# A change to a kernel

A Trainium2 kernel in raw Bass. Each change is traced through the code before it is run; then its result is given, and at the end why.

## The inputs

The reference program's inputs, by name, type and shape:

~~~text
x: float32 [8, 100, 512]
ctx_1024: float32 [8, 722, 512]
L0_attn_Wi: float32 [512, 512]
L0_attn_bi: float32 [512]
L0_attn_Wg: float32 [512, 512]
L0_attn_bg: float32 [512]
L0_attn_Wo: float32 [512, 512]
L0_attn_bo: float32 [512]
L0_xattn_gamma_media: float32 [512]
L0_xattn_beta_media: float32 [512]
L0_xattn_gamma_lat: float32 [512]
L0_xattn_beta_lat: float32 [512]
L0_xattn_Wq: float32 [512, 1024]
L0_xattn_bq: float32 [1024]
L0_xattn_Wkv: float32 [512, 2048]
L0_xattn_bkv: float32 [2048]
L0_xattn_Wo: float32 [1024, 512]
L0_xattn_bo: float32 [512]
L0_ffn_Wr: float32 [512, 8]
L0_ffn_br: float32 [8]
L0_ffn_W1: float32 [8, 512, 2048]
L0_ffn_W2: float32 [8, 2048, 512]
~~~

## The kernel

This version passes the check below. Parts that the changes do not touch are left out, as marked.

~~~python
from contextlib import ExitStack
import numpy as np
import concourse.bass as bass
from concourse import mybir
from concourse.alu_op_type import AluOpType as ALU
F32 = mybir.dt.float32
F32R = mybir.dt.float32r
I32 = mybir.dt.int32
ACT = mybir.ActivationFunctionType
AX = mybir.AxisListType.X
B, T, D = 8, 100, 512
MEDIA = 722
HEADS, DH = 8, 128
INNER = HEADS * DH
FFN, E = 2048, 8
P = 128
ND = D // P
NTOK = B * T
EPS = 1e-5
HALF = 4
HT = HALF * T
MC = -(-MEDIA // P)
KC = MC + 1
# ... lines 24 to 28 left out
DUP = P // 2
assert 0 < LAT0 < T and KLAST <= DUP
SH = [412, KEYS - 412]
ROWS = HEADS * T
RT = -(-ROWS // P)
RLAST = ROWS - (RT - 1) * P
GROUPS = [[0, 1], [2, 3], [4, 5, 6]]
GW = 2 * P + RLAST
TILE = 128
# ... lines 38 to 44 stand in the diff
NREC = 2 + E
def rows_of(tile):
    return RLAST if tile == RT - 1 else P
# ... lines 48 to 58 left out
        self.eng, self.sem, self.n, self.turn, self.per = eng, sem, 0, None, 0
    def add(self, ins):
        ins.then_inc(self.sem, 1)
        self.n += 1
        return ins
    def join(self):
        v = self.n if self.turn is None else self.turn * self.per + self.n
        self.eng.wait_ge(self.sem, v)
    def enter(self, turn, per):
        self.turn, self.per, self.start = turn, per, self.n
# ... lines 69 to 73 left out
        self.n, self.turn = self.start, None
class Ring:
    def __init__(self, banks, read, begin):
        self.banks, self.read, self.begin, self.n, self.turn, self.per = banks, read, begin, 0, 0, 0
    def at(self, turn, per, first):
        assert per % 2 == 0
        self.turn, self.per, self.n = turn, per, first
# ... lines 81 to 91 left out
class Memory:
    def __init__(self, nc):
        self.nc = nc
        self.at = -(-nc.sbuf_base // 64) * 64
        self.end = nc.sbuf_usable_end
        self.placed = []
    def __call__(self, name, shape, dtype=F32):
        size = int(np.prod(shape[1:])) * 4
        t = self.nc.alloc_sbuf_tensor_at(name, shape, dtype, offset=self.at)
        self.placed.append((t, self.at))
# ... lines 102 to 109 stand in the diff
    ctx = ExitStack()
    def sem(name):
        return ctx.enter_context(nc.semaphore(name))
    bank = [ctx.enter_context(nc.psum_tensor(f"bank{k}", [P, 512], F32)) for k in range(8)]
    def dram(name, shape, dtype=F32):
# ... lines 115 to 121 stand in the diff
    phalf = mem("phalf", [P, 16])
    gm = mem("gm", [P, D])
    bm = mem("bm", [P, D])
    bv = mem("bv", [P, HEADS])
    bk = mem("bk", [P, HEADS])
# ... lines 127 to 140 left out
    iota = mem("iota", [P, P])
# ... lines 142 to 151 stand in the diff
    xt_l = mem("xt_l", [P, ND, KEYS + 2], F32R)
    qt_h = mem("qt_h", [P, ND, ROWS + RLAST], F32R)
    qt_l = mem("qt_l", [P, ND, ROWS - RLAST], F32R)
    pr = [mem(f"pr{k}", [P, KPAD]) for k in range(3)]
# ... lines 156 to 162 stand in the diff
    x3b = mem("x3b", [P, D])
    x3t = mem("x3t", [P, ND, T])
    cqn = mem("cqn", [P, RT])
# ... lines 166 to 170 left out
    smx = mem("smx", [P, 6])
# ... lines 172 to 183 stand in the diff
    hs_l = mem.over(hs, "hs_l", [P, ND, NTOK], F32R)
    boa = mem.over(hs_h, "boa", [P, D])
# ... lines 186 to 214 stand in the diff
        wsl.append(mem(f"wsl{k}", [P, 4, FC], F32R))
    after = mem.at
    mem.at = raw_at
# ... lines 218 to 222 left out
    mem.at = after
# ... lines 224 to 248 left out
    s_x = [sem(f"s_xin{b}") for b in range(B)]
    s_w3 = [sem(f"s_w3_{k}") for k in range(3)]
    s_id, s_wk = sem("s_id"), sem("s_wk")
    s_wil = sem("s_wil")
    s_ca, s_wq, s_wb, s_cc, s_zout = sem("s_ca"), sem("s_wq"), sem("s_wb"), sem("s_cc"), sem("s_zout")
# ... lines 254 to 260 stand in the diff
    s_qout = [sem("s_qout0"), sem("s_qout1")]
    s_apart = sem("s_apart")
    s_rawz, s_lat = sem("s_rawz"), sem("s_lat")
# ... lines 264 to 275 stand in the diff
        "s_lm", "s_gate", "s_oh", "s_rk", "s_ohv", "s_tp", "s_idx", "s_ctl"))
    s_w = [sem(f"s_w{k}") for k in range(4)]
    s_wh, s_wl, s_vused = sem("s_wh"), sem("s_wl"), sem("s_vused")
    s_gat, s_gfree, s_x3g, s_xtp, s_xth, s_xtl = (sem(n) for n in (
        "s_gat", "s_gfree", "s_x3g", "s_xtp", "s_xth", "s_xtl"))
    s_hp, s_gelu, s_htp, s_hth, s_htl, s_yp, s_yo, s_out, s_yofree = (sem(n) for n in (
# ... lines 282 to 293 stand in the diff
    for what, k in plan:
        if what in ("T+", "Q+", "S+", "N+", "PT+"):
# ... lines 296 to 306 stand in the diff
        return Ring(tbank, s_tread, 0), Ring(zbank, s_zread, 1)
    def batches(eng, body, chain=None, per=0):
        with eng.Fori(0, B - 1) as b:
# ... lines 310 to 316 left out
        for what, k in events:
# ... lines 318 to 325 left out
    norms = [("A", 0), ("A", 1), ("B", 0), ("B", 1), ("C", 0), ("C", 1)] + [("H", b) for b in range(HALF)]
    norms += [("A", 2), ("A", 3), ("B", 2), ("B", 3), ("C", 2), ("C", 3)]
# ... lines 328 to 333 stand in the diff
    pieces = [(1, 0), (1, 1), (1, 2), (2, 0), (1, 3), (2, 1), (2, 2), (2, 3)]
    piece_of = {p: n for n, p in enumerate(pieces)}
    NW = len(pieces)
    last_expert = E - 1
    def slots(eng, body, chain=None, per=0):
        eng.wait_ge(s_ctl, 1)
# ... lines 340 to 345 left out
        def expert(e):
            at = (lambda r: ctl[0:1, r, e:e + 1]) if isinstance(e, int) else (lambda r: ctl[0:1, r, bass.ds(e, 1)])
# ... lines 348 to 363 left out
    def split_products(pe, dest, pairs, start, stop):
        n = len(pairs)
        for k, ((lh, ll), (rh, rl)) in enumerate(pairs):
            pe.matmul(dest, lh, rh, start=start and k == 0, stop=False)
            pe.matmul(dest, lh, rl, start=False, stop=False)
            last = pe.matmul(dest, ll, rh, start=False, stop=stop and k == n - 1)
        return last
    with ctx:
        block = ctx.enter_context(nc.Block())
# ... lines 373 to 379 stand in the diff
                             allow_slow_non_contiguous=True).then_inc(s_cq, 16)
                sp.dma_start(cqn[0:RLAST, RT - 1:RT], d_c[b, m:ROWS].rearrange("(p o) -> p o", o=1)).then_inc(s_cq, 16)
            for b in range(B):
# ... lines 383 to 389 stand in the diff
            for k, name in enumerate(("WiT", "WgT", "WoT")):
                sp.dma_start(w3[k][:], a[name].rearrange("(c p) n -> p c n", p=P)).then_inc(s_w3[k], 16)
# ... lines 392 to 394 left out
            def load_latents(b):
                sp.dma_start(raw[MLAST:P, MC - 1, :], d_ln[b, 0:LAT0, :]).then_inc(s_lat, 16)
# ... lines 397 to 405 left out
            loads_c = [(desc[:], a["desc"]), (eid[:], a["eid"]), (tokv[0:T, :], a["tokv"]),
                       (before[:], a["before"]), (ones[:], a["ones"]), (ones8[:], a["ones"][:, 0:E]),
                       (inner[:], a["inner"]), (sizes[:], a["sizes"]),
                       (iota[:], a["iota"]), (brb[:], bc(a["br"], E)), (bv[:], a["bv"]),
                       (wr[:], a["Wr"].rearrange("(c p) e -> p c e", p=P))]
# ... lines 411 to 442 stand in the diff
            sp.dma_start(d_tok[NTOK:NTOK + 1, :], x2b[0:1, :]).then_inc(s_zout, 16)
            sp.dma_start(x1b[0:T, :], d_x1[0]).then_inc(s_x1l, 16)
            sp.wait_ge(s_zout, 16)
            sp.sem_inc(s_x2out, 16)
            def batch(b, events):
                more = ("T+", 0) in events
                if more:
# ... lines 450 to 461 stand in the diff
                sp.wait_ge(s_x2, b + 1)
                sp.dma_start(d_tok[bass.ds(b * T, T), :], x2b[0:T, :]).then_inc(s_x2out, 16)
                if more:
                    sp.dma_start(x1b[0:T, :], d_x1[b + 1]).then_inc(s_x1l, 16)
# ... lines 466 to 477 left out
        def _(pool):
# ... lines 479 to 509 left out
            for b in range(B):
                pool.wait_ge(s_xha, b + 1)
                pool.tensor_tensor(xin[0:T, b, :], xin[0:T, b, :], boa[0:T, :], ALU.add).then_inc(s_xr, 1)
# ... lines 513 to 516 left out
            norm_rows(0)
# ... lines 518 to 526 stand in the diff
                ch.add(pool.tensor_scalar(rsx[0:T, 1:2], rsx[0:T, 0:1], EPS, 0.0, ALU.add, ALU.add))
# ... lines 528 to 530 left out
                pool.sem_inc(s_rsx, 1)
            def run(b, events):
                for what, k in events:
                    if what == "R" and k == 0:
                        router_std(b)
                    elif what == "X":
                        pool.wait_ge(s_xnh, b * KC + k + 1)
                        if k < KC - 1:
                            pool.tensor_tensor(xn_l[:, k, :], raw[:, k, :], xn_h[:, k, :].bitcast(F32), ALU.subtract
                                               ).then_inc(s_xnl, 1)
                        else:
                            part = (slice(DUP, P), k, slice(None))
                            pool.wait_ge(s_xnl, b * KC + k)
                            pool.tensor_tensor(xn_l[part], raw[part], xn_l[part].bitcast(F32), ALU.subtract
                                               ).then_inc(s_xnl, 1)
# ... lines 546 to 552 stand in the diff
            batches(pool, lambda b, events: steps(run, b, events), ch, POOL_B)
            router_std(B)
            pool.wait_ge(s_idx, 1)
            pool.wait_ge(s_x2out, 16 * (B + 1))
            pool.sem_inc(s_yofree, 1)
# ... lines 558 to 582 left out
        def _(pe):
# ... lines 584 to 606 left out
            for b, chunks in ([(0, [0, 1, 2]), (1, [0, 1, 2]), (0, [3]), (1, [3])]
# ... lines 608 to 613 left out
                cols = slice(b * T, (b + 1) * T)
# ... lines 615 to 620 left out
            def latents(half):
                for bb in range(HALF):
                    b = half * HALF + bb
                    pe.wait_ge(s_lnr, b + 1)
                    if b >= 2:
                        pe.wait_ge(s_tel, b - 1)
                    for c in range(ND):
                        last = pe.transpose(tbank[b % 2][:, c * T:(c + 1) * T], xh[0:T, b, c * P:(c + 1) * P],
# ... lines 629 to 660 stand in the diff
            def apart():
                pe.sem_inc(s_apart, 1)
            def run(b, events):
                for what, k in events:
                    if what == "T":
# ... lines 666 to 669 left out
                        t, _, _ = tb.take()
                        r = tcols(k)[1]
                        if r < P:
                            apart()
# ... lines 674 to 696 stand in the diff
                        for half in range(2):
                            cols = slice(at, at + SH[half])
# ... lines 699 to 712 left out
                    elif what == "PT":
                        pe.wait_ge(s_p, b * RT + k + 1)
                        r = rows_of(k)
                        for chunks in (range(0, 4), range(4, KC)):
                            tb.free(pe)
                            t, _, _ = tb.take()
# ... lines 719 to 830 left out
        def _(act):
# ... lines 832 to 843 left out
            for e in range(ND):
                if e >= 2:
                    act.wait_ge(s_hsc, e - 1)
                for w, dst in enumerate((ug, gg)):
                    for half in range(2):
                        act.wait_ge(s_ugp, n + 1)
                        act.activation(dst[e % 2][:, half * HT:(half + 1) * HT], bank[n % 4][:, 0:HT],
                                       (ACT.Identity, ACT.Sigmoid)[w], bias=ab[:, w, e:e + 1]).then_inc(s_ugs, 1)
# ... lines 852 to 854 left out
                    act.wait_ge(s_xr, B)
# ... lines 856 to 885 stand in the diff
            def run(b, events):
                for what, k in events:
                    if what == "T":
                        t, _, n = tb.take()
                        act.wait_ge(s_tb, n)
                        c0, w = tcols(k)
                        act.copy(xt_h[:, :, c0:c0 + w], t[:].rearrange("p (c n) -> p c n", c=ND)[:, :, 0:w]
                                 ).then_inc(s_hi, 1)
                    elif what == "X":
                        if k < KC - 1:
                            act.copy(xn_h[:, k, :], raw[:, k, :]).then_inc(s_xnh, 1)
                        else:
# ... lines 898 to 906 stand in the diff
                            act.copy(sl[half][0:RLAST, 0:SH[half]], s_pair[k % 2][half][RLAST:2 * RLAST, 0:SH[half]]
                                     ).then_inc(s_slc, 1)
                    elif what in "SE":
                        if k == 0:
                            act.wait_ge(s_padp, 1)
                        act.wait_ge(s_nb, b * RT + k + 1)
# ... lines 913 to 923 left out
                    elif what == "PT":
# ... lines 925 to 927 left out
                        for chunks in (range(0, 4), range(4, KC)):
                            t, _, u = tb.take()
# ... lines 930 to 983 left out
        def _(dve):
            ch = Chain(dve, s_dve)
            def stats(st, mv, src):
                ch.add(dve.bn_stats(st, src))
                ch.join()
                return ch.add(dve.bn_aggr(mv, st))
# ... lines 990 to 1000 stand in the diff
                    r = MLAST if c == MC - 1 else P
                    ch.add(dve.bn_aggr(mvr[0:r, c, :], str_[0:r, c, :]))
                tally(s_mvr)
            def rows_norm(turn):
                dve.wait_ge(s_rsr, turn + 1)
                for c in range(MC):
                    r = MLAST if c == MC - 1 else P
                    dve.tensor_scalar(raw[0:r, c, :], raw[0:r, c, :], mvr[0:r, c, 0:1], rsr[0:r, c:c + 1],
                                      ALU.subtract, ALU.mult).then_inc(s_apr, 1)
            def low(dst, src, high):
                return dve.tensor_tensor(dst, src, high.bitcast(F32), ALU.subtract)
# ... lines 1012 to 1014 left out
            def low_rows(b, n, src, done):
                dve.wait_ge(s_tha, n + 1)
                part = (slice(None), slice(None), slice(b * T, (b + 1) * T))
# ... lines 1018 to 1029 left out
            for b in range(B):
                dve.tensor_scalar(xh[0:T, b, :], xin[0:T, b, :], mva[0:T, 0, b, 0:1], rsa[0:T, 0, b:b + 1],
                                  ALU.subtract, ALU.mult).then_inc(s_xha, 1)
            for b in range(B):
# ... lines 1034 to 1041 stand in the diff
                ch.add(dve.tensor_scalar(og[:], g[:], -1.0, 1.0, ALU.mult, ALU.add))
                ch.join()
                ch.add(dve.tensor_tensor(u[:], u[:], og[:], ALU.mult))
                ch.add(dve.memset(g[:].rearrange("p (b t) -> p b t", b=B)[:, :, 0:1], 0.0))
                ch.join()
# ... lines 1047 to 1054 stand in the diff
                    for b in bs:
                        dve.wait_ge(s_op, b + 1)
# ... lines 1057 to 1059 left out
                        dve.sem_inc(s_x1, 1)
# ... lines 1061 to 1077 left out
                elif what == "C":
# ... lines 1079 to 1083 left out
                    for b in bs:
# ... lines 1085 to 1092 stand in the diff
            tb, zb = rings()
            hi = [0, 0]
            def high_part():
                hi[0] += 1
                dve.wait_ge(s_hi, hi[1] * HI_USES + hi[0])
# ... lines 1098 to 1100 left out
            def run(b, events):
                for what, k in events:
                    if what == "T":
                        t, read, _ = tb.take()
                        high_part()
                        c0, w = tcols(k)
# ... lines 1107 to 1124 stand in the diff
                    elif what == "S":
                        s0, s1 = s_pair[k % 2]
                        m = rows_of(k)
                        if k < RT - 1:
                            dve.wait_ge(s_s, b * RT + k + 1)
                        else:
                            for half in range(2):
                                dve.wait_ge(s_slc, b * 2 + half + 1)
                                part = (slice(0, RLAST), slice(0, SH[half]))
# ... lines 1134 to 1153 left out
                    elif what == "PT":
# ... lines 1155 to 1157 left out
                        for chunks in (range(0, 4), range(4, KC)):
                            t, read, _ = tb.take()
                            high_part()
                            n = len(chunks)
                            part = (slice(None), slice(chunks[0], chunks[0] + n), slice(col, col + r))
# ... lines 1163 to 1176 left out
                    elif what == "Y":
# ... lines 1178 to 1182 left out
                        dve.wait_ge(s_x1l, b * 16 + 16)
                        dve.wait_ge(s_x2out, b * 16 + 16)
                        ch.add(dve.tensor_tensor(x2b[0:T, :], z[0:T, :], x1b[0:T, :], ALU.add))
# ... lines 1186 to 1193 stand in the diff
                        dve.sem_inc(s_apart, 1)
# ... lines 1195 to 1206 left out
                    elif what == "R" and k == 3:
                        t, read, _ = router_bank[0]
# ... lines 1209 to 1214 left out
            def batch(b, events):
                tb.at(b, TB_USES, TB0)
                zb.at(b, ZB_USES, 0)
                hi[0], hi[1] = HI0, b
# ... lines 1219 to 1225 stand in the diff
            dve.wait_ge(s_lnout, 16 * B)
            ch.add(dve.memset(xn_h[DUP:P, KC - 1, :].bitcast(F32), 0.0))
# ... lines 1228 to 1344 left out
def kernel(**inputs):
# ... lines 1346 to 1349 left out
    arrays = {
# ... lines 1351 to 1358 left out
        "bk": t(src["L0_xattn_bkv"][:INNER].reshape(HEADS, P).T),
        "bv": t(src["L0_xattn_bkv"][INNER:].reshape(HEADS, P).T), "Wo_x": src["L0_xattn_Wo"], "bo_x": src["L0_xattn_bo"],
# ... lines 1361 to 1366 stand in the diff
        "before": np.triu(np.ones((P, P), np.float32), 1) - np.float32(1),
        "inner": np.broadcast_to((np.arange(B) > 0).astype(np.float32), (P, E, B)).copy(),
# ... lines 1369 to 1381 left out
~~~

## The check

Each version is built for the chip and then run in the instruction-level simulator with its race detector on. The run must end, and the outputs must be finite and agree with the reference within bounds. A version can fail by a data race, a semaphore race, a deadlock, NaN or inf, wrong values, a read of memory that it has not written, or a refusal by the build. The simulator fills memory that was never written with NaN and refuses most reads of bytes that still belong to an earlier tile.

## Change 1, to the kernel above

~~~diff
--- before.py
+++ after.py
@@ -38,7 +38,7 @@
 NOV = NTOK // TILE
 NSLOT = E + NOV + 2
 LAST_SLOT = E + NOV - 1
-N_CA, N_WB, N_CC = 9, 2, 12
+N_CA, N_WB, N_CC = 10, 2, 12
 POOL_B, DVE_B = 4 + 2 * MC, 58
 FC = 512
 NF = FFN // FC
@@ -102,8 +102,8 @@
         self.at += -(-size // 64) * 64
         assert self.at <= self.end, (name, self.at, self.end)
         return t
-    def over(self, other, name, shape, dtype=F32):
-        at = [at for t, at in self.placed if t is other][0]
+    def over(self, other, name, shape, dtype=F32, skip=0):
+        at = [at for t, at in self.placed if t is other][0] + skip * 4
         return self.nc.alloc_sbuf_tensor_at(name, shape, dtype, offset=at)
 def build(nc, a, out):
     mem = Memory(nc)
@@ -115,7 +115,7 @@
         return nc.dram_tensor(name, shape, dtype, kind="Internal").ap()
     d_ln = dram("scr_latents", (B, T, D))
     d_x1 = dram("scr_x1", (B, T, D))
-    d_q = dram("scr_q", (B, P, ROWS))
+    d_q = dram("scr_q", (B, P, HEADS * ND * T))
     d_c = dram("scr_c", (B, ROWS))
     d_tok = dram("scr_tokens", (NTOK + 1, D))
     ident = mem("ident", [P, P])
@@ -142,10 +142,11 @@
     before = mem("before", [P, P])
     ones = mem("ones", [P, P])
     base = mem.at
-    wk = mem("wk", [P, HEADS, D])
     wv = mem("wv", [P, ND, INNER])
     wo = mem("wo", [P, HEADS, D])
-    base_b = mem.at
+    qf = mem("qf", [P, HEADS, ND, T])
+    base_b = base + 6 * ND * D * 4
+    mem.at = base_b
     xn_h = mem("xn_h", [P, KC, D], F32R)
     xn_l = mem("xn_l", [P, KC, D], F32R)
     xt_h = mem("xt_h", [P, ND, KEYS + 2], F32R)
@@ -156,7 +157,6 @@
     pt_h = mem("pt_h", [P, KC, GW], F32R)
     pt_l = mem("pt_l", [P, KC, GW], F32R)
     zt = mem("zt", [P, ND, GW])
-    qb = mem("qb", [P, ROWS])
     ot = mem("ot", [P, ROWS])
     x1b = mem("x1b", [P, D])
     x2b = mem("x2b", [P, D])
@@ -172,12 +172,18 @@
     sl = [mem(f"sl{k}", [P, SH[k]]) for k in range(2)]
     rsm = mem("rsm", [P, 8])
     mem.at = base
-    w3 = [mem(f"w3_{k}", [P, ND, D]) for k in range(3)]
-    w3_h = [mem(f"w3_h{k}", [P, ND, D], F32R) for k in range(3)]
+    w3 = [mem(f"w3_{k}", [P, ND, D]) for k in range(2)]
+    w3_h = [mem(f"w3_h{k}", [P, ND, D], F32R) for k in range(2)]
+    w3.append(mem("w3_2", [P, ND, D]))
+    w3_h.append(mem("w3_h2", [P, ND, D], F32R))
     w3_l = [mem.over(w3[k], f"w3_l{k}", [P, ND, D], F32R) for k in range(3)]
-    crow = mem.over(w3_h[1], "crow", [P, HEADS, HALF, T])
-    mem.at = base_b
+    wk = mem.over(w3[0], "wk", [P, HEADS, D])
+    wk_l = mem.over(w3[0], "wk_l", [P, HEADS, D], F32R)
+    wk_h = mem.over(w3_h[0], "wk_h", [P, HEADS, D], F32R)
+    assert mem.at == base_b
     xin = mem("xin", [P, B, D])
+    st = [mem.over(xin, "st0", [P, HALF, ND, T])]
+    st.append(mem.over(xin, "st1", [P, HALF, ND, T], skip=HALF * ND * T))
     xh = mem("xh", [P, B, D])
     hs = mem("hs", [P, ND, NTOK])
     hs_h = mem("hs_h", [P, ND, NTOK], F32R)
@@ -186,29 +192,36 @@
     wq = mem("wq", [P, ND, INNER])
     wq_h = mem("wq_h", [P, ND, INNER], F32R)
     wq_l = mem.over(wq, "wq_l", [P, ND, INNER], F32R)
-    qa = mem("qa", [P, HEADS, HALF, T])
-    mem.at -= HEADS * HALF * T * 4
+    qa = mem.over(hs, "qa", [P, HEADS, HT])
+    qa_l = mem.over(hs, "qa_l", [P, HEADS, HT], F32R)
+    qa_h = mem("qa_h", [P, HEADS, HT], F32R)
+    mem.at -= HEADS * HT * 4
     ug = [mem(f"ug{k}", [P, NTOK]) for k in range(2)]
     gg = [mem(f"gg{k}", [P, NTOK]) for k in range(2)]
     xa_h = mem("xa_h", [P, ND, NTOK], F32R)
     xa_l = mem("xa_l", [P, ND, NTOK], F32R)
     og = mem("og", [P, NTOK])
+    c8 = mem.over(og, "c8", [P, 2, HT])
     gl = mem("gl", [P, D])
     bl = mem("bl", [P, D])
     box = mem("box", [P, D])
     ab = mem("ab", [P, 2, ND])
     bq = mem("bq", [P, HEADS])
-    bqs = mem("bqs", [P, HEADS])
+    bkm = mem("bkm", [P, HEADS, HEADS])
+    bkm_h = mem("bkm_h", [P, HEADS, HEADS], F32R)
+    bkm_l = mem("bkm_l", [P, HEADS, HEADS], F32R)
     sta = mem("sta", [P, B, 6])
     mva = mem("mva", [P, 3, B, 2])
     rsa = mem("rsa", [P, 3, B])
     mem.at = base
-    stage = [mem(f"stage{k}", [P, 4, FC]) for k in range(4)]
+    late = [mem(f"stage{k}", [P, 4, FC]) for k in (2, 3)]
     xg_h = mem("xg_h", [P, ND, TILE], F32R)
     xg_l = mem("xg_l", [P, ND, TILE], F32R)
     ht_h = [mem(f"ht_h{k}", [P, 4, TILE], F32R) for k in range(2)]
     ht_l = [mem(f"ht_l{k}", [P, 4, TILE], F32R) for k in range(2)]
     ohp = mem("ohp", [P, B, P])
+    stage = [mem(f"stage{k}", [P, 4, FC]) for k in (0, 1)] + late
+    assert mem.at == base_b
     wsh, wsl = [], []
     for k in range(8):
         wsh.append(mem(f"wsh{k}", [P, 4, FC], F32R))
@@ -254,7 +267,8 @@
     s_dve, s_act, s_pool = sem("s_dve"), sem("s_act"), sem("s_pool")
     s_mva, s_rsa, s_xha, s_tpa, s_tea = sem("s_mva"), sem("s_rsa"), sem("s_xha"), sem("s_tpa"), sem("s_tea")
     s_wa, s_wah, s_wal, s_tha, s_hsh, s_hsl = (sem(n) for n in ("s_wa", "s_wah", "s_wal", "s_tha", "s_hsh", "s_hsl"))
-    s_lnout, s_bqs, s_padq, s_padp = sem("s_lnout"), sem("s_bqs"), sem("s_padq"), sem("s_padp")
+    s_lnout, s_bkm, s_padq, s_padp = sem("s_lnout"), sem("s_bkm"), sem("s_padq"), sem("s_padp")
+    s_wkh, s_wkl, s_qah, s_qal, s_qd = sem("s_wkh"), sem("s_wkl"), sem("s_qah"), sem("s_qal"), sem("s_qd")
     s_ugp, s_ugs, s_hsc, s_xr = sem("s_ugp"), sem("s_ugs"), sem("s_hsc"), sem("s_xr")
     s_op, s_x1, s_lnr, s_x1r = sem("s_op"), sem("s_x1"), sem("s_lnr"), sem("s_x1r")
     s_tpl, s_tel, s_qp, s_qe, s_out_a = sem("s_tpl"), sem("s_tel"), sem("s_qp"), sem("s_qe"), sem("s_out_a")
@@ -264,12 +278,12 @@
     s_cp, s_ce, s_cout = sem("s_cp"), sem("s_ce"), sem("s_cout")
     s_raw, s_rawfree, s_mvr, s_rsr, s_apr, s_ln = (sem(n) for n in (
         "s_raw", "s_rawfree", "s_mvr", "s_rsr", "s_apr", "s_ln"))
-    s_qb, s_qbfree, s_x1l, s_x1free, s_x2, s_x2out, s_cq, s_cqfree = (sem(n) for n in (
-        "s_qb", "s_qbfree", "s_x1l", "s_x1free", "s_x2", "s_x2out", "s_cq", "s_cqfree"))
+    s_qb, s_x1l, s_x1free, s_x2, s_x2out, s_cq, s_cqfree = (sem(n) for n in (
+        "s_qb", "s_x1l", "s_x1free", "s_x2", "s_x2out", "s_cq", "s_cqfree"))
     s_tb, s_zb = sem("s_tb"), sem("s_zb")
     s_tread, s_zread = [sem("s_tread0"), sem("s_tread1")], [sem("s_zread0"), sem("s_zread1")]
-    s_hi, s_xnh, s_xnl, s_s, s_nb, s_exp, s_p, s_qp2, s_qread = (sem(n) for n in (
-        "s_hi", "s_xnh", "s_xnl", "s_s", "s_nb", "s_exp", "s_p", "s_qp2", "s_qread"))
+    s_hi, s_xnh, s_xnl, s_s, s_nb, s_exp, s_p, s_qread = (sem(n) for n in (
+        "s_hi", "s_xnh", "s_xnl", "s_s", "s_nb", "s_exp", "s_p", "s_qread"))
     s_slc = sem("s_slc")
     s_mvx, s_rsx, s_x3, s_x3t, s_lp = (sem(n) for n in ("s_mvx", "s_rsx", "s_x3", "s_x3t", "s_lp"))
     s_lm, s_gate, s_oh, s_rk, s_ohv, s_tp, s_idx, s_ctl = (sem(n) for n in (
@@ -282,12 +296,12 @@
         "s_hp", "s_gelu", "s_htp", "s_hth", "s_htl", "s_yp", "s_yo", "s_out", "s_yofree"))
     def bc(vec, n, parts=P):
         return vec.rearrange("(o n) -> o n", o=1).broadcast_to([parts, n])
-    plan = [("PT", 1), ("S", 2), ("R", 0), ("Z", (0, 0)), ("Z", (0, 1)), ("N", 2), ("S", 3), ("L+", 0), ("Z", (0, 2)),
-            ("N", 3), ("Z", (0, 3)), ("PT", 2), ("V", 0), ("PT", 3), ("S", 4), ("R", 1), ("Z", (1, 0)), ("N", 4),
-            ("Z", (1, 1)), ("L+", 1), ("R", 2), ("S", 5), ("R", 3), ("N", 5), ("S", 6), ("Z", (1, 2)), ("Z", (1, 3)),
-            ("E", 6), ("N", 6), ("PT", 4), ("V", 1), ("PT", 5), ("Q+", 0), ("Q+", 1), ("PT", 6), ("Q+", 2), ("Q+", 3),
-            ("Z", (2, 0)), ("T+", 0), ("T+", 1), ("Z", (2, 1)), ("T+", 2), ("T+", 3), ("Q+", 4), ("Z", (2, 2)),
-            ("T+", 4), ("T+", 5), ("Q+", 5), ("Q+", 6), ("T+", 6), ("Q+", 7), ("Z", (2, 3)), ("S+", 0), ("X+", 0),
+    plan = [("PT", 1), ("S", 2), ("R", 0), ("Z", (0, 0)), ("Z", (0, 1)), ("N", 2), ("S", 3), ("B+", 0), ("Z", (0, 2)),
+            ("N", 3), ("Z", (0, 3)), ("PT", 2), ("B+", 1), ("V", 0), ("PT", 3), ("S", 4), ("R", 1), ("Z", (1, 0)),
+            ("N", 4), ("Z", (1, 1)), ("L+", 0), ("R", 2), ("S", 5), ("R", 3), ("N", 5), ("S", 6), ("Z", (1, 2)),
+            ("Z", (1, 3)), ("E", 6), ("N", 6), ("PT", 4), ("V", 1), ("PT", 5), ("PT", 6),
+            ("Z", (2, 0)), ("Q+", 0), ("T+", 0), ("T+", 1), ("Z", (2, 1)), ("Q+", 1), ("T+", 2), ("T+", 3),
+            ("Z", (2, 2)), ("Q+", 2), ("T+", 4), ("T+", 5), ("T+", 6), ("Q+", 3), ("Z", (2, 3)), ("S+", 0), ("X+", 0),
             ("X+", 1), ("V", 2), ("N+", 0), ("S+", 1), ("X+", 2), ("X+", 3), ("N+", 1), ("PT+", 0), ("Y", 0),
             ("X+", 4), ("X+", 5), ("X+", 6)]
     first = []
@@ -296,11 +310,10 @@
             first.append((what[:-1], k))
         if what == "T+":
             first.append(("X", k))
-    TB0, HI0 = KC + 2, KC + 2 * ND + 2
+    TB0, HI0 = KC + 2, KC + ND + 2
     TB_USES = KC + 2 * RT + 1
     ZB_USES = 3 * (ND + 1) + 1
-    HI_USES = KC + 2 * ND + 2 * RT
-    qbank = [bank[2], bank[3], bank[0], bank[1]]
+    HI_USES = KC + ND + 2 * RT
     s_pair = [(bank[0], bank[1]), (bank[2], bank[3])]
     tbank, zbank = (bank[4], bank[5]), (bank[6], bank[7])
     def rings():
@@ -328,6 +341,17 @@
     norms += [("H", b) for b in range(HALF, B)]
     obank = [bank[6], bank[7], bank[0], bank[1], bank[2], bank[3], bank[6], bank[7]]
     stds = [e for e in norms if e[0] in "AB"]
+    q_units = []
+    for half in range(2):
+        q_units += [("q", half, h, 0) for h in range(HEADS)]
+        q_units += [("k", half, h, dc) for h in range(HEADS) for dc in range(ND)]
+    by_act = [what == "q" or dc % 2 == 0 for what, _, _, dc in q_units]
+    def free_unit(eng, u):
+        mine = by_act[u]
+        eng.wait_ge(s_qe if mine else s_qd, sum(x == mine for x in by_act[:u + 1]))
+    def stage_rows(half, h):
+        last = half * (HEADS + HEADS * ND) + HEADS + h * ND + ND - 1
+        return sum(by_act[:last + 1]), last + 1 - sum(by_act[:last + 1])
     slot_plan = [("M", 0), ("W", 0), ("M", 1), ("H", 0), ("W", 1), ("M", 2), ("H", 1), ("W", 2), ("O", 0), ("W", 3),
                  ("G", 1), ("M", 3), ("H", 2), ("W", 4), ("O", 1), ("X", 1), ("H", 3), ("W", 5), ("O", 2), ("W", 6),
                  ("O", 3), ("R", 0), ("K", 1), ("W", 7)]
@@ -373,7 +397,7 @@
         @block.sync
         def _(sp):
             def load_queries(b):
-                sp.dma_start(qb[:], d_q[b]).then_inc(s_qb, 16)
+                sp.dma_start(qf[:].rearrange("p h c t -> p (h c t)"), d_q[b]).then_inc(s_qb, 16)
             def load_bias_rows(b):
                 m = (RT - 1) * P
                 sp.dma_start(cqn[:, 0:RT - 1], d_c[b, 0:m].rearrange("(i p) -> p i", p=P),
@@ -383,7 +407,8 @@
                 sp.dma_start(xin[0:T, b, :], a["x"][b]).then_inc(s_x[b], 16)
             loads_a = [(ident[:], a["ident"]), (phalf[:], a["phalf"]), (boa[:], bc(a["bo_a"], D)),
                        (ab[:], a["ab"]), (bq[:], a["bq"]), (gl[:], bc(a["gl"], D)), (bl[:], bc(a["bl"], D)),
-                       (box[:], bc(a["bo_x"], D)), (gm[:], bc(a["gm"], D)), (bm[:], bc(a["bm"], D)), (bk[:], a["bk"])]
+                       (box[:], bc(a["bo_x"], D)), (gm[:], bc(a["gm"], D)), (bm[:], bc(a["bm"], D)), (bk[:], a["bk"]),
+                       (bkm[:], a["mask8"])]
             assert len(loads_a) - 2 == N_CA
             for dst, src in loads_a[:2]:
                 sp.dma_start(dst, src).then_inc(s_id, 16)
@@ -411,32 +436,35 @@
             for dst, src in loads_c:
                 sp.dma_start(dst, src).then_inc(s_cc, 16)
             assert len(loads_c) == N_CC
-            sp.wait_ge(s_op, B)
+            sp.wait_ge(s_ugp, 4 * ND)
             sp.dma_start(wk[:], a["WkT"].rearrange("(h p) d -> p h d", p=P)).then_inc(s_wk, 16)
             for b in range(B):
                 sp.wait_ge(s_lnr, b + 1)
                 sp.dma_start(d_ln[b], xh[0:T, b, :]).then_inc(s_lnout, 16)
+            for b in range(B):
+                sp.wait_ge(s_x1r, b + 1)
+                sp.dma_start(d_x1[b], xin[0:T, b, :]).then_inc(s_out_a, 16)
             sp.wait_ge(s_lnout, 16 * B)
             load_latents(0)
             for half in range(2):
-                sp.wait_ge(s_qe, HEADS * (half + 1))
-                if half:
+                for h in range(HEADS):
+                    acts, dves = stage_rows(half, h)
+                    sp.wait_ge(s_qe, acts)
+                    sp.wait_ge(s_qd, dves)
+                    sp.dma_start(d_q[half * HALF:(half + 1) * HALF, :, h * ND * T:(h + 1) * ND * T].rearrange(
+                        "b p n -> p b n"), st[h % 2][:].rearrange("p b c t -> p b (c t)")).then_inc(s_qout[h % 2], 16)
+                sp.wait_ge(s_ce, half + 1)
+                sp.dma_start(d_c[half * HALF:(half + 1) * HALF, :].rearrange("b (h t) -> h b t", h=HEADS),
+                             c8[0:HEADS, half, :].rearrange("h (b t) -> h b t", b=HALF)).then_inc(s_cout, 16)
+                if not half:
+                    sp.wait_ge(s_op, B)
+                    for s in s_qout:
+                        sp.wait_ge(s, 16 * HEADS // 2)
                     load_queries(0)
-                for bb in range(HALF):
-                    sp.dma_start(d_q[half * HALF + bb].rearrange("p (h t) -> p h t", h=HEADS), qa[:, :, bb, :]
-                                 ).then_inc(s_qout[half], 16)
-                sp.wait_ge(s_ce, HEADS * (half + 1))
-                for bb in range(HALF):
-                    b = half * HALF + bb
-                    sp.dma_start(d_c[b:b + 1, :].rearrange("o (h t) -> o h t", h=HEADS), crow[0:1, :, bb, :]
-                                 ).then_inc(s_cout, 16)
-                if not half:
-                    for b in range(B):
-                        sp.wait_ge(s_x1r, b + 1)
-                        sp.dma_start(d_x1[b], xin[0:T, b, :]).then_inc(s_out_a, 16)
-            sp.wait_ge(s_cout, 16 * B)
+            sp.wait_ge(s_cout, 16 * 2)
             sp.wait_ge(s_padq, 1)
             load_bias_rows(0)
+            sp.wait_ge(s_qp, len(q_units))
             sp.dma_start(wv[:], a["Wv"].rearrange("(c p) n -> p c n", p=P)).then_inc(s_wb, 16)
             sp.dma_start(wo[:], a["Wo_x"].rearrange("(h p) n -> p h n", p=P)).then_inc(s_wb, 16)
             sp.wait_ge(s_out_a, 16 * B)
@@ -450,12 +478,12 @@
                     sp.wait_ge(s_rawfree, b + 1)
                     load_context(b + 1, b + 1)
                     load_latents(b + 1)
-                    sp.wait_ge(s_qbfree, b + 1)
+                    sp.wait_ge(s_qread, (b + 1) * 3 * ND)
                     load_queries(b + 1)
                     sp.wait_ge(s_cqfree, b + 1)
                     load_bias_rows(b + 1)
                 else:
-                    sp.wait_ge(s_qbfree, B)
+                    sp.wait_ge(s_qread, B * 3 * ND)
                     load_weights(0, 0, range(2))
                     sp.wait_ge(s_vused, 1)
                     load_weights(0, 0, range(2, 4))
@@ -518,9 +546,18 @@
             for n, (what, g) in enumerate(stds):
                 k, bs = 1 + "AB".index(what), slice(2 * g, 2 * g + 2)
                 inv_std(rsa[0:T, k, bs], mva[0:T, k, bs, 1], 2, T, s_mva, n + 2, s_rsa)
+            def low_queries(half):
+                for h in range(HEADS):
+                    pool.wait_ge(s_qah, half * HEADS + h + 1)
+                    free_unit(pool, half * HEADS * (1 + ND) + h)
+                    pool.tensor_tensor(qa_l[:, h, :], qa[:, h, :], qa_h[:, h, :].bitcast(F32), ALU.subtract
+                                       ).then_inc(s_qal, 1)
             pool.wait_ge(s_lnr, B)
             for b in range(B):
                 pool.tensor_tensor(xin[0:T, b, :], xin[0:T, b, :], box[0:T, :], ALU.add).then_inc(s_x1r, 1)
+            pool.wait_ge(s_x1r, B)
+            low_queries(0)
+            low_queries(1)
             def router_std(turn):
                 pool.wait_ge(s_mvx, turn + 1)
                 apart()
@@ -546,7 +583,7 @@
                         if k == KC - 1:
                             pool.wait_ge(s_xnl, b * KC + KC)
                             pool.sem_inc(s_rawfree, 1)
-                    elif what == "L" and k == 0:
+                    elif what == "B" and k == 1:
                         rows_std(b)
                         norm_rows(b)
             run(0, first)
@@ -629,32 +666,40 @@
                                             ident[0:T, 0:T])
                     last.then_inc(s_tpl, 1)
             latents(0)
+            u = 0
             for half in range(2):
+                cols = slice(half * HT, (half + 1) * HT)
                 pe.wait_ge(s_tel, HALF * (half + 1))
                 for h in range(HEADS):
-                    n = half * HEADS + h
-                    if n < 4:
-                        pe.wait_ge(s_x1, n + 3)
-                    if n >= 4:
-                        pe.wait_ge(s_qe, n - 3)
-                    cols = slice(half * HT, (half + 1) * HT)
+                    if u < 4:
+                        pe.wait_ge(s_x1, u + 3)
+                    else:
+                        free_unit(pe, u - 4)
                     split_products(
-                        pe, bank[n % 4][:, 0:HT],
+                        pe, bank[u % 4][:, 0:HT],
                         [((wq_h[:, c, h * P:(h + 1) * P], wq_l[:, c, h * P:(h + 1) * P]),
                           (xa_h[:, c, cols], xa_l[:, c, cols])) for c in range(ND)], True, True).then_inc(s_qp, 1)
+                    u += 1
                 if not half:
                     latents(1)
                 for h in range(HEADS):
-                    n = half * HEADS + h
-                    pe.wait_ge(s_qe, n + 1)
-                    if n == 0:
-                        pe.wait_ge(s_x1, B)
-                    if n >= 2:
-                        pe.wait_ge(s_ce, n - 1)
-                    pe.matmul(zbank[n % 2][0:1, 0:HT], bk[:, h:h + 1], qa[:, h, :, :].rearrange("p b t -> p (b t)"),
-                              start=True, stop=True).then_inc(s_cp, 1)
-            pe.wait_ge(s_ce, 2 * HEADS)
-            pe.wait_ge(s_wk, 16)
+                    pe.wait_ge(s_wkl, h // 4 + 1)
+                    pe.wait_ge(s_qal, half * HEADS + h + 1)
+                    for dc in range(ND):
+                        free_unit(pe, u - 4)
+                        part = (slice(None), h, slice(dc * P, (dc + 1) * P))
+                        split_products(pe, bank[u % 4][:, 0:HT], [((wk_h[part], wk_l[part]), (qa_h[:, h, :], qa_l[:, h, :]))],
+                                       True, True).then_inc(s_qp, 1)
+                        u += 1
+                if not half:
+                    pe.wait_ge(s_x1, B)
+                    pe.wait_ge(s_bkm, 1)
+                split_products(pe, zbank[half][0:HEADS, 0:HT],
+                               [((bkm_h[:, h, :], bkm_l[:, h, :]), (qa_h[:, h, :], qa_l[:, h, :])) for h in range(HEADS)],
+                               True, True).then_inc(s_cp, 1)
+            pe.wait_ge(s_ce, 2)
+            for u in range(len(q_units) - 4, len(q_units)):
+                free_unit(pe, u)
             tb, zb = rings()
             for s in s_zread:
                 pe.sem_inc(s, 1)
@@ -674,23 +719,10 @@
                         for c in range(ND):
                             last = pe.transpose(t[:, c * P:c * P + r], raw[0:r, k, c * P:(c + 1) * P], ident[0:r, 0:r])
                         last.then_inc(s_tb, 1)
-                    elif what == "Q":
-                        dc, hg = k // 2, k % 2
-                        if k == 0:
-                            pe.wait_ge(s_qb, b * 16 + 16)
-                        if k >= 4:
-                            pe.wait_ge(s_qread, b * 2 * ND + k - 3)
-                        elif not isinstance(b, int) or b > 0:
-                            pe.wait_ge(s_exp, b * RT - (k < 2))
-                        for hh in range(4):
-                            h = hg * 4 + hh
-                            last = pe.matmul(qbank[k % 4][:, hh * T:(hh + 1) * T], wk[:, h, dc * P:(dc + 1) * P],
-                                             qb[:, h * T:(h + 1) * T], start=True, stop=True)
-                        last.then_inc(s_qp2, 1)
                     elif what == "S":
                         if k == 0:
                             tb.all_read(pe)
-                            pe.wait_ge(s_qread, (b + 1) * 2 * ND)
+                            pe.wait_ge(s_qread, (b + 1) * 3 * ND)
                         elif k >= 2:
                             pe.wait_ge(s_exp, b * RT + k - 1)
                         at = 0
@@ -856,30 +888,40 @@
                 act.copy(hs_h[:, e, :], hs[:, e, :]).then_inc(s_hsh, 1)
                 if e < 2:
                     high_weight(3 + e)
-            act.wait_ge(s_bqs, 1)
             act.wait_ge(s_hsl, ND)
+            for k in range(2):
+                act.wait_ge(s_wk, 16)
+                act.copy(wk_h[:, 4 * k:4 * k + 4, :], wk[:, 4 * k:4 * k + 4, :]).then_inc(s_wkh, 1)
             def latents(half):
                 for b in range(half * HALF, (half + 1) * HALF):
                     act.wait_ge(s_tpl, b + 1)
                     act.copy(xa_h[:, :, b * T:(b + 1) * T], tbank[b % 2][:, 0:ND * T].rearrange("p (c t) -> p c t", c=ND)
                              ).then_inc(s_tha, 1)
             latents(0)
-            for half in range(2):
-                for h in range(HEADS):
+            act.wait_ge(s_op, B)
+            for u, (what, half, h, dc) in enumerate(q_units):
+                if what == "q":
+                    act.wait_ge(s_qp, u + 1)
+                    act.activation(qa[:, h, :], bank[u % 4][:, 0:HT], ACT.Identity, bias=bq[:, h:h + 1]).then_inc(s_qah, 1)
+                    act.activation(qa_h[:, h, :], bank[u % 4][:, 0:HT], ACT.Identity, bias=bq[:, h:h + 1]
+                                   ).then_inc(s_qe, 1)
+                    if h == HEADS - 1 and not half:
+                        latents(1)
+                        act.wait_ge(s_out_a, 16 * B)
+                elif by_act[u]:
                     n = half * HEADS + h
-                    act.wait_ge(s_qp, n + 1)
-                    if half and not h:
-                        act.wait_ge(s_qout[0], 16 * HALF)
-                        act.wait_ge(s_cout, 16 * HALF)
-                    act.activation(qa[:, h, :, :].rearrange("p b t -> p (b t)"), bank[n % 4][:, 0:HT], ACT.Identity,
-                                   bias=bqs[:, h:h + 1], scale=float(DH) ** -0.5).then_inc(s_qe, 1)
-                if not half:
-                    latents(1)
-                for h in range(HEADS):
-                    n = half * HEADS + h
-                    act.wait_ge(s_cp, n + 1)
-                    act.copy(crow[0:1, h, :, :].rearrange("p b t -> p (b t)"), zbank[n % 2][0:1, 0:HT]
-                             ).then_inc(s_ce, 1)
+                    if n >= 2:
+                        act.wait_ge(s_qout[h % 2], 16 * (n // 2))
+                    act.wait_ge(s_qp, u + 1)
+                    act.activation(st[h % 2][:, :, dc, :], bank[u % 4][:, 0:HT].rearrange("p (b t) -> p b t", b=HALF),
+                                   ACT.Identity, scale=float(DH) ** -0.5).then_inc(s_qe, 1)
+                if (what, h, dc) == ("k", HEADS - 1, ND - 1):
+                    act.wait_ge(s_cp, half + 1)
+                    act.activation(c8[0:HEADS, half, :], zbank[half][0:HEADS, 0:HT], ACT.Identity,
+                                   scale=float(DH) ** -0.5).then_inc(s_ce, 1)
+            act.wait_ge(s_cout, 16 * 2)
+            for s in s_qout:
+                act.wait_ge(s, 16 * HEADS)
             act.wait_ge(s_out_a, 16 * B)
             act.wait_ge(s_lnout, 16 * B)
             tb, zb = rings()
@@ -898,9 +940,12 @@
                             act.copy(xn_h[0:DUP, k, :], raw[0:DUP, k, :])
                             act.copy(xn_l[:, k, :], raw[:, k, :]).then_inc(s_xnh, 1)
                     elif what == "Q":
-                        dc, hg = k // 2, k % 2
-                        act.wait_ge(s_qp2, b * 2 * ND + k + 1)
-                        act.copy(qt_h[:, dc, hg * 4 * T:(hg + 1) * 4 * T], qbank[k % 4][:, 0:4 * T]).then_inc(s_hi, 1)
+                        if k == 0:
+                            act.wait_ge(s_qb, b * 16 + 16)
+                            if not isinstance(b, int) or b > 0:
+                                act.wait_ge(s_s, b * RT)
+                        act.copy(qt_h[:, k, 0:ROWS].rearrange("p (h t) -> p h t", h=HEADS), qf[:, :, k, :]
+                                 ).then_inc(s_hi, 1)
                     elif what == "S" and k == RT - 1:
                         act.wait_ge(s_s, b * RT + k + 1)
                         for half in range(2):
@@ -990,11 +1035,14 @@
             def tally(s):
                 ch.join()
                 dve.sem_inc(s, 1)
-            def rows_stats(turn):
-                dve.wait_ge(s_raw, turn * 32 + 32)
-                for c in range(MC):
+            def rows_stats(turn, part):
+                if part == 0:
+                    dve.wait_ge(s_raw, turn * 32 + 32)
+                for c in range(part * MC // 2, (part + 1) * MC // 2):
                     r = MLAST if c == MC - 1 else P
                     ch.add(dve.bn_stats(str_[0:r, c, :], raw[0:r, c, :]))
+                if part == 0:
+                    return
                 ch.join()
                 dve.sem_inc(s_apart, 1)
                 for c in range(MC):
@@ -1034,8 +1082,12 @@
                 low_rows(b, b, bank[b], s_tea)
             low_weight(1)
             dve.wait_ge(s_ca, 16 * N_CA)
-            ch.add(dve.tensor_scalar(bqs[:], bq[:], float(DH) ** -0.5, None, ALU.mult))
-            tally(s_bqs)
+            ch.add(dve.tensor_tensor(bkm[:], bkm[:], bk[:].unsqueeze(2).broadcast_to([P, HEADS, HEADS]), ALU.mult))
+            ch.join()
+            ch.add(dve.tensor_copy(bkm_h[:], bkm[:]))
+            ch.join()
+            ch.add(low(bkm_l[:], bkm[:], bkm_h[:]))
+            tally(s_bkm)
             for e in range(ND):
                 g, u = gg[e % 2], ug[e % 2]
                 dve.wait_ge(s_ugs, 4 * e + 4)
@@ -1047,8 +1099,11 @@
                 dve.tensor_tensor_scan(hs[:, e, :], g[:], u[:], 0.0, ALU.mult, ALU.add).then_inc(s_hsc, 1)
                 dve.wait_ge(s_hsh, e + 1)
                 low(hs_l[:, e, :], hs[:, e, :], hs_h[:, e, :]).then_inc(s_hsl, 1)
-                if e < 2:
-                    (rows_stats, rows_norm)[e](0)
+                if e == 0:
+                    rows_stats(0, 0)
+                    rows_stats(0, 1)
+                elif e == 1:
+                    rows_norm(0)
             for what, g in norms:
                 bs = range(2 * g, 2 * g + 2)
                 if what == "A":
@@ -1085,8 +1140,22 @@
                         dve.scalar_tensor_tensor(xh[0:T, b, :], xh[0:T, b, :], rsa[0:T, 2, b:b + 1], bl[0:T, :],
                                                  ALU.mult, ALU.add).then_inc(s_lnr, 1)
                 elif what == "H":
+                    if g == HALF:
+                        for k in range(2):
+                            dve.wait_ge(s_wkh, k + 1)
+                            part = (slice(None), slice(4 * k, 4 * k + 4), slice(None))
+                            low(wk_l[part], wk[part], wk_h[part]).then_inc(s_wkl, 1)
                     low_rows(g, B + g, tbank[g % 2], s_tel)
-            dve.wait_ge(s_qe, 2 * HEADS)
+            dve.wait_ge(s_out_a, 16 * B)
+            for u, (what, half, h, dc) in enumerate(q_units):
+                if not by_act[u]:
+                    n = half * HEADS + h
+                    if n >= 2:
+                        dve.wait_ge(s_qout[h % 2], 16 * (n // 2))
+                    dve.wait_ge(s_qp, u + 1)
+                    dve.tensor_scalar(st[h % 2][:, :, dc, :], bank[u % 4][:, 0:HT].rearrange("p (b t) -> p b t", b=HALF),
+                                      float(DH) ** -0.5, None, ALU.mult).then_inc(s_qd, 1)
+            dve.wait_ge(s_qp, len(q_units))
             ch.add(dve.memset(x2b[:], 0.0))
             ch.add(dve.memset(cqn[:], 0.0))
             tally(s_padq)
@@ -1107,18 +1176,14 @@
                         low(xt_l[:, :, c0:c0 + w], t[:].rearrange("p (c n) -> p c n", c=ND)[:, :, 0:w],
                             xt_h[:, :, c0:c0 + w]).then_inc(read, 1)
                     elif what == "Q":
-                        dc, hg = k // 2, k % 2
                         high_part()
-                        cols = slice(hg * 4 * T, (hg + 1) * 4 * T)
-                        if hg:
-                            n = 4 * T - RLAST
-                            low(qt_h[:, dc, ROWS:ROWS + RLAST], qbank[k % 4][:, n:4 * T], qt_h[:, dc, ROWS - RLAST:ROWS])
-                            cols = slice(4 * T, ROWS - RLAST)
-                        else:
-                            n = 4 * T
-                        low(qt_l[:, dc, cols], qbank[k % 4][:, 0:n], qt_h[:, dc, cols]).then_inc(s_qread, 1)
-                        if k == 2 * ND - 1:
-                            dve.sem_inc(s_qbfree, 1)
+                        m, n = (HEADS - 1) * T, T - RLAST
+                        low(qt_l[:, k, 0:m].rearrange("p (h t) -> p h t", t=T), qf[:, 0:HEADS - 1, k, :],
+                            qt_h[:, k, 0:m].rearrange("p (h t) -> p h t", t=T)).then_inc(s_qread, 1)
+                        low(qt_l[:, k, m:m + n], qf[:, HEADS - 1, k, 0:n], qt_h[:, k, m:m + n]).then_inc(s_qread, 1)
+                        low(qt_h[:, k, ROWS:ROWS + RLAST], qf[:, HEADS - 1, k, n:T], qt_h[:, k, m + n:ROWS]
+                            ).then_inc(s_qread, 1)
+                        if k == ND - 1:
                             dve.wait_ge(s_cq, b * 32 + 32)
                             ch.add(dve.tensor_copy(cq[:], cqn[:]))
                             tally(s_cqfree)
@@ -1186,8 +1251,10 @@
                         ch.join()
                         dve.sem_inc(read, 1)
                         dve.sem_inc(s_x2, 1)
+                    elif what == "B":
+                        rows_stats(b, k)
                     elif what == "L":
-                        (rows_stats, rows_norm)[k](b)
+                        rows_norm(b)
                     elif what == "R" and k == 0:
                         ch.add(dve.bn_stats(stx[0:T, :], x2b[0:T, :]))
                         ch.join()
@@ -1219,7 +1286,8 @@
                 steps(run, b, events)
             split_at = first.index(("S", 0))
             run(0, first[:split_at])
-            dve.wait_ge(s_qout[1], 16 * HALF)
+            for s in s_qout:
+                dve.wait_ge(s, 16 * HEADS)
             for k in range(3):
                 ch.add(dve.memset(pr[k][:], 0.0))
             dve.wait_ge(s_out_a, 16 * B)
@@ -1361,6 +1429,7 @@
         "Wr": src["L0_ffn_Wr"], "br": src["L0_ffn_br"], "W1": src["L0_ffn_W1"], "W2": src["L0_ffn_W2"],
         "ident": np.eye(P, dtype=np.float32),
         "phalf": np.full((P, 16), -0.5, np.float32),
+        "mask8": np.broadcast_to(np.eye(HEADS, dtype=np.float32), (P, HEADS, HEADS)).copy(),
         "desc": np.broadcast_to(np.arange(E, 0, -1, dtype=np.float32), (P, B, E)).copy(),
         "eid": np.broadcast_to(np.arange(E, dtype=np.float32), (P, B, E)).copy(),
         "tokv": np.arange(-NTOK, 0, dtype=np.float32).reshape(B, T).T.copy(),
~~~

### Trace

1. Diff in order.
- `N_CA` 9→10; `over` gains `skip`; `d_q` becomes `(B, P, HEADS*ND*T)`.
- Late layout: `wk` and `qb` leave, `qf` enters, and `base_b` is fixed at `base + 6*ND*D*4`.
- Early layout: `w3` order changes; `wk`/`wk_l` lie over `w3[0]`, `wk_h` over `w3_h[0]`, `st` over `xin`, `qa`/`qa_l` over `hs`, `qa_h` over `ug`/`gg`, `c8` over `og`; `bkm*` are new.
- Expert layout: stages are reordered.
- Semaphores: `s_bkm, s_wkh, s_wkl, s_qah, s_qal, s_qd` in; `s_bqs, s_qp2, s_qbfree` out.
- Plan: `B+` is split from `L+`, and Q has 4 events instead of 8; `HI0` and `HI_USES` follow; `q_units` is new.
- SP, Pool, PE, ACT and DVE: the key projection of the queries moves to the prologue; Q in the loop only splits `qf`.

2. Space. `wv` 16384 + `wo` 16384 + `qf` 12800 = 45568 ≤ 49152. Early: six tiles of 8192 = 49152, so `assert mem.at == base_b` holds. `w3_0`,`w3_1` are adjacent, as are `w3_h0`,`w3_h1`, so `wk` and `wk_h` (16384 each) fit. Expert: 16384 + 4096 + 8192 + 4096 + 16384 = 49152, also exact. `qa` needs 8·400·4 = 12800, as `hs` has; `ug`+`gg` are 12800; `c8` is 3200, as `og`; both `st` are 12800 of 16384 bytes.

3. Does the `wk` DMA overwrite weights in use? `sp.wait_ge(s_ugp, 4 * ND)` is 16, all gate products (4 chunks × 2 × 2), the last uses of `w3` 0 and 1. ACT writes `wk_h` after `s_wk`, hence after those too. `w3_2` and `w3_h2` (the output weight) are untouched until `qf` is loaded, behind `sp.wait_ge(s_op, B)`. `wv`/`wo` land after `s_qp` = 80. Closed.

4. Who writes each new operand under its name? `wk_h`: ACT copy. `wk_l`: DVE `low` at `("H", 4)` after `s_wkh`. `qa_h`: ACT. `qa_l`: Pool after `s_qah` and `free_unit`, so both ACT writes are done. `bkm_h`,`bkm_l`: DVE with joins between. All high and low parts have F32R outputs. Pool touches only SBUF. `bq` is now read by ACT without `s_bqs`: ACT earlier waits `s_hsl`, which DVE raises after `s_ca` ≥ 160, and 12 − 2 loads match `N_CA` = 10. Ordered.

5. Unit counts. Each half has 8 + 32 = 40 units; bank is `u % 4`. u=0..3 wait `s_x1` 3..6, matching `obank` entries 2..5. u=8 waits unit 4 (`s_qe` ≥ 5). u=13 waits unit 9, DVE's first (`s_qd` ≥ 1). u=40 waits unit 36, ACT's. The last four are awaited before the rings. Even `dc` goes to ACT on banks 0 and 2, odd to DVE on banks 1 and 3, each after its own `s_qp`, so no bank has two users.

6. Can half 1 overwrite `qa` while PE still reads `qa_l` or `qa_h`? ACT waits `s_cp` ≥ 1 after the last half-0 unit, and the `bkm` products are PE's last readers. First overwrite: `hs_l` is read until `s_op`, and `act.wait_ge(s_op, B)` stands before the unit loop. Closed both times.

7. `st` over `xin`: ACT waits `s_out_a` 128 before its first `st` write, DVE before its loop; those are the DMAs reading `xin`. Reuse: n=2 waits `s_qout[0]` ≥ 16, n=15 waits `s_qout[1]` ≥ 112, the seven earlier odd copies. SP issues a copy only after `stage_rows`, so two copies on one semaphore are never in flight together. `load_queries(0)` waits 64 on each: four heads. Batches 4 to 7 come after `s_qread` counts that follow ACT's wait for 128.

8. Is there a cycle in the prologue? ACT needs `s_wk`, which needs only gate products. `latents(0)` feeds DVE H 0..3, then A2..C3; PE's `s_x1` ≥ 5 and 6 come from A2. After q unit 7 ACT runs `latents(1)` before waiting `s_out_a`; PE runs its own `latents(1)` before the k units; DVE's H 4..7 therefore finish. `s_out_a` needs `s_x1r`, which needs `s_lnr` = 8, from C3 before H 4. `wk_l` then waits for copies ACT made earlier. No cycle.

9. Late tiles move down by `qb`'s 3200 bytes. Relative to `base_b`, with KEYS 822, `x2b` is near 117 KB and falls in `xa_l`. Its memset waits `s_qp` = 80, after every read of `xa`. `cqn` is behind the same wait, and `x1b`'s DMA follows SP's. `qt`, `xt` and `xn` are written by ACT after `s_cout`, 128 on both `s_qout`, `s_out_a` and `s_lnout`; DVE follows through `s_hi`, and Pool, which writes most of `xn_l`, through `s_xnh`. The `pr` and `xn_h` memsets wait too. `KPAD` and the `raw_at` line are left out.

10. Loop counts. Q now gives one `s_hi` each: per batch KC + ND + 2·RT = 7 + 4 + 14, and the first run 7 + 4 + 2 = `HI0`. DVE raises `s_qread` three times per Q, 12 per batch, as PE and SP wait. Columns: 700 + 68 = 768 in `qt_l`, and 800..832 in `qt_h`.

11. The removed PE block carried `s_exp` waits guarding banks 0–3. Can `S+ 0` overwrite scores of tile 6, or `S+ 1` those of tile 5? `S` with k=0 waits `s_qread` (b+1)·12. DVE raises that after `s_hi` from ACT's Q copies, which stand after `("E", 6)` on ACT; DVE's own S and N work precedes its Q. The Trainium skill calls both queues strict FIFO and says an engine-attached update fires on completion, so the bank readers precede the update. `qt` reuse: ACT waits `s_s` b·RT, all prior score products. `qf` reload waits the last `s_qread`. Closed.

12. `rows_stats` in two parts: chunks 0..2 and 3..5, same adds, so `DVE_B` = 58 stands; the join is in part 1 before `bn_aggr`. Pool takes `B` 1 where it took `L` 0; `R` 0 precedes in the plan, and DVE's `L+ 0` comes later without needing a Pool step beyond `rows_std`.

13. Values: `qa` is unscaled with bias `bq`; `st` and `c8` each apply `DH ** -0.5` once. The `mask8` product puts head h's bias in row h, and SP writes c8 as `h b t`. `d_q` order h, c, t equals `qf`. Stage 0 and 1 lie over `qf`, loaded after `s_qread` 96; 2 and 3 over `wv` after `s_vused`.

14. No fault found. The riskiest access is `S+ 0` writing banks 0 and 1 without its old `s_exp` guard; the line closing it is `pe.wait_ge(s_qread, (b + 1) * 3 * ND)`, reached through ACT's queue after `E` 6. What remains uncertain is left-out layout and builder limits. The forecast is a pass.

Verdict before the run: it passes the check (chance of passing: 82 in 100).

### Result

The version passed the check. It also gave the right result on a Trainium2 chip.

## Why change 1 passed

A near version failed with a data race:

~~~text
RaceCondition: Single-core race (core 0)
WRITE(qf_73) without proper synchronization with prior op READ(qf_73) which is DVE instruction #200, but this WRITE is only synchronized with DVE instructions through #197. The current op is SDMA packets on HWDGE queue of SP (qSPDynamicHW) engines 0,1,2,3,4,5,6,7,8,9,10,11,12,13,14,15 (#88 on engine 0).
Prior Instruction I-5344 : DVE TensorTensor wait:S[s_hi]>=11 out=[dt.float32r@qt_l_79_set+2304:[[3072, 128], [1, 700]]] in=[dt.float32@qf_73_set+300:[[3200, 128], [400, 7], [1, 100]], dt.float32@qt_h_78_set+2496:[[3328, 128], [1, 700]]] op=AluOpType.subtract 
[cut]
~~~

From that version to this one (the hunks that bear on the fault; one other is left out):

~~~diff
--- before.py
+++ after.py
@@ -479,10 +479,10 @@
                     load_context(b + 1, b + 1)
                     load_latents(b + 1)
-                    sp.wait_ge(s_qbfree, b + 1)
+                    sp.wait_ge(s_qread, (b + 1) * 3 * ND)
                     load_queries(b + 1)
                     sp.wait_ge(s_cqfree, b + 1)
                     load_bias_rows(b + 1)
                 else:
-                    sp.wait_ge(s_qbfree, B)
+                    sp.wait_ge(s_qread, B * 3 * ND)
                     load_weights(0, 0, range(2))
                     sp.wait_ge(s_vused, 1)
@@ -723,5 +723,5 @@
                         if k == 0:
                             tb.all_read(pe)
-                            pe.wait_ge(s_qread, (b + 1) * ND)
+                            pe.wait_ge(s_qread, (b + 1) * 3 * ND)
                         elif k >= 2:
                             pe.wait_ge(s_exp, b * RT + k - 1)
@@ -1180,10 +1180,9 @@
                         m, n = (HEADS - 1) * T, T - RLAST
                         low(qt_l[:, k, 0:m].rearrange("p (h t) -> p h t", t=T), qf[:, 0:HEADS - 1, k, :],
-                            qt_h[:, k, 0:m].rearrange("p (h t) -> p h t", t=T))
-                        low(qt_l[:, k, m:m + n], qf[:, HEADS - 1, k, 0:n], qt_h[:, k, m:m + n])
+                            qt_h[:, k, 0:m].rearrange("p (h t) -> p h t", t=T)).then_inc(s_qread, 1)
+                        low(qt_l[:, k, m:m + n], qf[:, HEADS - 1, k, 0:n], qt_h[:, k, m:m + n]).then_inc(s_qread, 1)
                         low(qt_h[:, k, ROWS:ROWS + RLAST], qf[:, HEADS - 1, k, n:T], qt_h[:, k, m + n:ROWS]
                             ).then_inc(s_qread, 1)
                         if k == ND - 1:
-                            dve.sem_inc(s_qbfree, 1)
                             dve.wait_ge(s_cq, b * 32 + 32)
                             ch.add(dve.tensor_copy(cq[:], cqn[:]))
~~~

The easiest place to break was the reload of `qf` for the next batch. A queued DMA overwrites it, while DVE reads it in three `low` instructions per `k`.

The near version let SP go on `sp.wait_ge(s_qbfree, b + 1)`, raised by the standalone `dve.sem_inc(s_qbfree, 1)`. Only the third `low` carried `s_qread`, and SP did not wait on that.

The message names the pair. The read is DVE instruction #200, I-5344, waiting `S[s_hi]>=11`. Its `qf` offset 300 and `qt_l` offset 2304 = 3·768 make it the first `low` of `k` = 3 in the first run (7 T + 4 Q = 11). The DMA was ordered with DVE only through #197. The write is likely `load_queries(1)`.

The rule is on the PSUM skill page: a standalone sequencer increment fires once prior instructions are dispatched, not completed, while an increment attached to the engine instruction fires on completion.

Now all three `low` carry `.then_inc(s_qread, 1)`, and SP waits `(b + 1) * 3 * ND`: 12 for `b` = 0. The count of 12 needs every read of `qf` finished. In step with it, PE's wait rises from `(b + 1) * ND` to `(b + 1) * 3 * ND`; left at 4 it would be met during `k` = 1 (not run).

The trace in hindsight. Step 11 decided it with "`qf` reload waits the last `s_qread`", which step 10's count of three increments per Q, 12 per batch, supports. It gave this one clause; just before, it had cited for the score banks that an engine-attached update fires on completion, but it did not set a standalone increment against that; step 14 ranked the score banks as riskier.

Step 5 is false in "so no bank has two users": ACT also empties the q units in banks 1 and 3, where DVE empties the odd-`dc` units. `free_unit` and `s_qp` keep them apart in time.

Step 9's "near 117 KB" rests on the left-out `KPAD`. The pass settles the layout and build doubts of step 14.

To carry over. When a DMA reload waits for vector reads of its buffer, check that the awaited increment is carried by the last reading instruction itself or a later vector instruction on the same queue, or by a standalone `sem_inc` only behind a wait or an explicit drain that covers those reads, and that each waiter's count is scaled to match.
